# A change to a kernel

A Trainium2 kernel in raw Bass. Each change is traced through the code before it is run; then its result is given, and at the end why.

## The inputs

The reference program's inputs, by name, type and shape:

~~~text
x: float32 [8, 256, 256]
ctx_512: float32 [8, 120, 128]
L0_xattn_Wq: float32 [256, 256]
L0_xattn_bq: float32 [256]
L0_xattn_Wk: float32 [128, 256]
L0_xattn_bk: float32 [256]
L0_xattn_Wv: float32 [128, 256]
L0_xattn_bv: float32 [256]
L0_xattn_Wo: float32 [256, 256]
L0_xattn_bo: float32 [256]
L0_ffn_w_gate: float32 [1024, 256]
L0_ffn_w_up: float32 [1024, 256]
L0_ffn_w_down: float32 [256, 1024]
L1_xattn_ln1_g: float32 [256]
L1_xattn_ln1_b: float32 [256]
L1_xattn_ln2_g: float32 [256]
L1_xattn_ln2_b: float32 [256]
L1_xattn_a1_wq: float32 [16, 256, 32]
L1_xattn_a1_wk: float32 [16, 256, 32]
L1_xattn_a1_wv: float32 [16, 256, 32]
L1_xattn_a1_li1_w: float32 [512, 256]
L1_xattn_a1_li1_b: float32 [256]
L1_xattn_a1_lnx_g: float32 [256]
L1_xattn_a1_lnx_b: float32 [256]
L1_xattn_a1_lny_g: float32 [256]
L1_xattn_a1_lny_b: float32 [256]
L1_xattn_a1_ln3_g: float32 [256]
L1_xattn_a1_ln3_b: float32 [256]
L1_xattn_a1_li2_w: float32 [256, 1024]
L1_xattn_a1_li2_b: float32 [1024]
L1_xattn_a1_li3_w: float32 [1024, 256]
L1_xattn_a1_li3_b: float32 [256]
L1_xattn_a2_wq: float32 [16, 256, 32]
L1_xattn_a2_wk: float32 [16, 128, 32]
L1_xattn_a2_wv: float32 [16, 128, 32]
L1_xattn_a2_li1_w: float32 [512, 256]
L1_xattn_a2_li1_b: float32 [256]
L1_xattn_a2_lnx_g: float32 [256]
L1_xattn_a2_lnx_b: float32 [256]
L1_xattn_a2_lny_g: float32 [128]
L1_xattn_a2_lny_b: float32 [128]
L1_xattn_a2_ln3_g: float32 [256]
L1_xattn_a2_ln3_b: float32 [256]
L1_xattn_a2_li2_w: float32 [256, 1024]
L1_xattn_a2_li2_b: float32 [1024]
L1_xattn_a2_li3_w: float32 [1024, 256]
L1_xattn_a2_li3_b: float32 [256]
L1_ffn_W1: float32 [8, 256, 1024]
L1_ffn_W2: float32 [8, 1024, 256]
L1_ffn_Wg: float32 [256, 8]
L1_ffn_bg: float32 [8]
~~~

## The kernel

This version passes the check below. Parts that the changes do not touch are left out, as marked.

~~~python
from contextlib import ExitStack
import concourse.bass as bass
from concourse import mybir
F32 = mybir.dt.float32
BF16 = mybir.dt.bfloat16
F32R = mybir.dt.float32r
I32 = mybir.dt.int32
ALU = mybir.AluOpType
ACT = mybir.ActivationFunctionType
AX = mybir.AxisListType
P = 128
B, S, D = 8, 256, 256
# ... lines 13 to 18 left out
T = S // P
# ... lines 20 to 22 left out
TOKENS = B * S
NP = B // 2
PT_TILES = 2 * T
PS = 2 * S
# ... lines 27 to 35 left out
L0_UNITS, A1_UNITS, A2_UNITS = 2 * B, 4 * B, 2 * B
TOTAL_AT, ROUND_AT = 4, (6, 9, 12)
FIRST = {"L0": 0, "a1": L0_UNITS, "a2": L0_UNITS + A1_UNITS}
COUNT = {"L0": L0_UNITS, "a1": A1_UNITS, "a2": A2_UNITS}
def build(nc, ins, out):
    ctx = ExitStack()
    with ctx:
# ... lines 43 to 68 left out
        maxT = layer("maxT", [P, S], F32R)
# ... lines 70 to 76 left out
        r_a = layer("r_a", [P, 10432])
# ... lines 78 to 96 left out
        def view(region, at, shape, dt=F32):
# ... lines 98 to 134 left out
        PT_FIRST = view(r_a, 0, [4, 2 * S])
        PT_SECOND = {"L0": view(r_a, 6400, [4, 2 * S]), "a1": view(r_w, 3072, [4, 2 * S]), "a2": view(r_k, 0, [4, 2 * S])}
        PT_LATER = view(r_k, 0, [4, 2 * S])
        PM = view(r_a, 2048, [4, 2, P])
        MX = max_rows[:]
        OS = [view(r_a, 3328 + 1024 * k, [2, 2 * S]) for k in range(2)]
        TS = view(r_a, 5376, [2 * S])
        RT = [view(r_a, at, [2 * S]) for at in (5888, 2048)]
# ... lines 143 to 176 left out
        AM2, SC2, SU2 = 456, 458, 460
        def sa(at, n, rows=P):
            return small[0:rows, at:at + n]
        def li1_banks(p, a):
            return ps[:, 6:8, :] if a == "a2" and p == 1 else ps[:, 0:2, :]
        def q0_bank(p, m):
            return 2 + m if p + 1 < NP else (4, 7)[m]
        def last_rows(h):
            return ps[:, 4 + h, :].rearrange("p (m s) -> p m s", m=KC)
        def bank(h, b, n=1):
            return ps[:, 4 * h + b, :] if n == 1 else ps[:, 4 * h + b:4 * h + b + n, :]
        def row_bank(j, n=1):
            return ps[:, j, :] if n == 1 else ps[:, j:j + n, :]
        def key_bank(j, n=1):
# ... lines 191 to 198 stand in the diff
        FB = [view(r_a, 2 * INNER + D * k, [KC, P]) for k in range(2)]
        class Area:
            def __init__(self, region, at, end):
                self.region, self.at, self.end = region, at, end
            def take(self, words):
                self.at += words
                assert self.at <= self.end
                return self.region[:, self.at - words:self.at]
        area = Area(r_a, 2560, 3072)
        number = area.take(LATER * E).rearrange("p (u e) -> p u e", e=E)
        block_row, own_no = area.take(LATER), area.take(1)
        tile_row = area.take(TILES * LATER).rearrange("p (t b) -> p t b", t=TILES)
        area = Area(r_a, 6144, 6400)
        lane_no = area.take(P // 2).bitcast(BF16)
# ... lines 213 to 224 left out
                self.place, self.out_of = (wide_area.take(tiles * E).rearrange("p (t e) -> p t e", e=E) for _ in range(2))
                self.lanes = wide_area.take(tiles * P // 2).bitcast(BF16).rearrange("p (t l) -> p t l", t=tiles)
                self.counts = ps[:, 0 if first == 0 else 7, 0:(tiles + 1) * E]
                self.ids = ps[:, 1 if first == 0 else 7, 0:blocks]
        ps = ctx.enter_context(nc.psum_tensor("ps", [P, 8, 512], F32))
        area_w = Area(r_w, 0, 5120)
        ROUTES = [Route(0, EARLY, EARLY_TILES, area, Area(flat_max, 0, T * P), Area(r_a, 9472, 10432)),
                  Route(EARLY, LATER, TILES, area_w, area_w, area_w)]
        def first_weights(b):
            return (b + 2) % W1_BUFS
        NAMES = ["x_loaded0", "x_loaded1", "x_loaded2", "x_loaded3", "x0_half", "xh0_half", "ctx_loaded", "w0_loaded", "pv_loaded", "bv0_loaded", "bv_loaded",
                 "q_loaded0", "q_loaded1", "q_loaded2", "wo_loaded", "moe_loaded", "a1_loaded", "li_a1_loaded", "a2_loaded",
                 "ctx2_loaded", "li_a2_loaded", "x5_stored", "x5h_stored",
                 "const_ready", "masks_ready", "sel_ready", "pvT_done", "pv_ready", "bkm_ready", "vm_zeroed",
# ... lines 239 to 245 stand in the diff
                 "li1_done", "xb_ready", "yb_ready", "xh3_ready", "x3T_done", "ft3_ready", "xhq_ready", "xqT_done", "ftq_ready",
                 "r_done", "r_ready", "dn_done", "y_ready", "cxh_ready", "cyT_done", "cyT_ready", "d_lid_ready",
                 "x5_last_stored", "x5h_last_stored", "x5_half", "chosen", "x5_ready", "dn_half", "xh_half", "xT_half", "fq_half", "logits_done", "lg_ready", "x_pre_ready"]
        w2_loaded = ctx.enter_context(nc.semaphore("w2_loaded"))
        sem = {n: layer_sems.enter_context(nc.semaphore(n)) for n in NAMES}
        ENAMES = ["ids_ready", "counts_done", "route_chain", "slots_ready", "lanes_ready", "ids_done", "experts_known",
                  "xhatT_done", "feat_ready", "h_done", "gelu_done", "out_done", "z_ready"]
        es = {n: ctx.enter_context(nc.semaphore("e_" + n)) for n in ENAMES}
        w1_loaded = [ctx.enter_context(nc.semaphore(f"w1_loaded{k}")) for k in range(W1_BUFS)]
        rows_loaded = [ctx.enter_context(nc.semaphore(f"rows_loaded{k}")) for k in range(ROWS)]
        scattered = [ctx.enter_context(nc.semaphore(f"scattered{k}")) for k in range(2)]
        UNIT_OF, TOTAL = {}, L0_UNITS + A1_UNITS + A2_UNITS
        for a in ("L0", "a1", "a2"):
            per = COUNT[a] // B
            for i in range(COUNT[a]):
                UNIT_OF[FIRST[a] + i] = (a, i // per, i % per)
        def queries(n, j, x, t=None):
            a, b, m = UNIT_OF[n]
            q = (QT0 if a == "L0" else QT)[b // 2][32 * j:32 * j + 32]
            m = 2 * m + x if a == "a2" else m
            at = (b % 2) * S
            return q[:, m, at:at + S] if t is None else q[:, m, at + t * P:at + (t + 1) * P]
        def keys(n, j, x=None):
            a, b, m = UNIT_OF[n]
            if a == "L0":
                k = KM0[32 * j:32 * j + 32]
                return k[:, 2 * m:2 * m + 2, b, :] if x is None else k[:, 2 * m + x, b, :]
            if a == "a1":
                k = KT[b // 2][32 * j:32 * j + 32]
                at = (b % 2) * S
                return k[:, m, at:at + S] if x is None else k[:, m, at + (1 - x) * P:at + (2 - x) * P]
            return KT2[b // 2][32 * j:32 * j + 32, 2 * m + x, b % 2, :]
        def values(n, j, x):
            a, b, m = UNIT_OF[n]
            if a == "L0":
                return VM[0:KV, b, 4 * m + j, x, :]
            if a == "a1":
                return V1[b // 2][:, (b % 2) * T + 1 - x, (4 * m + j) * D1:(4 * m + j + 1) * D1]
            return V2[b][0:KV, (4 * (2 * m + x) + j) * D1:(4 * (2 * m + x) + j + 1) * D1]
        def attended_rows(n):
            a, b, m = UNIT_OF[n]
            q = slice((b % 2) * S, (b % 2 + 1) * S)
            if a == "a2":
                return QT[b // 2][:, 2 * m:2 * m + 2, q], OS[n % 2][:, 0, :].rearrange("p (x q) -> p x q", x=2), \
                    RT[n % 2].rearrange("p (x q) -> p x q", x=2)
            return (QT0 if a == "L0" else QT)[b // 2][:, m, q], OS[n % 2][:, 0, 0:S], RT[n % 2][:, 0:S]
        def weights_buf(n):
            a, b, m = UNIT_OF[n]
            if n % 2 == 0:
                return PT_FIRST
            return PT_LATER if a == "a1" and n - FIRST["a1"] > MOVED_AT else PT_SECOND[a]
        def nkeys(n):
            return P if UNIT_OF[n][0] == "a1" else KV
        def column(n, x):
            return slice(S * x, S * (x + 1)) if n is None or UNIT_OF[n][0] == "a1" else slice(PS_KV * x, PS_KV * (x + 1))
        with nc.Block() as block:
            @block.sync
            def _(sp):
# ... lines 304 to 313 left out
                for h, name in enumerate(("x0_half", "x_loaded0")):
                    load(name, X[0][:, 2 * h:2 * h + 2, :], x_rows[S * h:S * (h + 1), :].rearrange("(t q) n -> q t n", q=P))
# ... lines 316 to 344 left out
                sp.wait_ge(sem["pv_done"], FIRST["a1"] + MOVED_AT)
# ... lines 346 to 351 left out
                sp.wait_ge(sem["pv_done"], TOTAL)
# ... lines 353 to 388 left out
            def _(pool):
# ... lines 390 to 433 left out
                    pool.memset(half_ones[:, x, 16 * x:16 * x + 16], 1.0)
                pool.affine_select(out=strict[:], in_=strict[:], compare_op=ALU.is_gt, fill=0.0, base=0,
                                   pattern=[[1, P]], channel_multiplier=-1).then_inc(sem["const_ready"], 1)
                pool.wait_ge(sem["const_ready"], 3)
                pool.affine_select(out=own16[:], in_=own16[:], compare_op=ALU.is_gt, fill=0.0, base=16,
                                   pattern=[[16, 8]], channel_multiplier=-1)
                for x in range(2):
                    last = pool.affine_select(out=own_row[:, x, :], in_=own_row[:, x, :], compare_op=ALU.not_equal, fill=1.0,
                                              base=-2 * x - 1, pattern=[[-32, 4]], channel_multiplier=1)
                last.then_inc(sem["masks_ready"], 1)
                rstd(2)
                rstd(2)
                for p in range(1, NP):
                    rstd()
# ... lines 448 to 453 stand in the diff
                    if i < COUNT[a]:
                        pool.wait_ge(sem["max_ready"], FIRST[a] + i + 1)
                for i in range(L0_UNITS):
                    if i == L0_UNITS - 1:
                        rstd()
                    scaled(i, i + 1)
# ... lines 460 to 466 stand in the diff
                rstd(twice=True)
                rstd()
                rstd()
                rstd(twice=True)
                rstd()
                rstd(twice=True)
                rstd()
                rstd(twice=True)
                rstd()
                def causal(n, h):
                    pool.wait_ge(sem["exp_done"], 2 * n + (1 if h == 1 else 2))
                    for x in range(2):
                        q0 = S * x + (1 - x) * P
                        ins_ = pool.affine_select(out=PM[:, 2 * h:2 * h + 2, x, :], in_=weights_buf(n)[:, 2 * h:2 * h + 2, q0:q0 + P],
                                                  compare_op=ALU.is_gt, fill=0.0, base=0, pattern=[[0, 2], [-1, P]],
                                                  channel_multiplier=1)
                        ins_.then_inc(sem["pm_ready"], 1)
# ... lines 484 to 486 left out
                n0 = FIRST["a1"]
                for i in range(A1_UNITS):
                    if i >= 1:
                        pool.wait_ge(sem["pv_done"], n0 + i)
                    causal(n0 + i, 1)
                    causal(n0 + i, 0)
                    if i % 2 == 1:
                        pool.wait_ge(sem["c_xh_ready"], i // 8 + 1)
                        past_maxima("a1", i + 2)
# ... lines 496 to 498 left out
                def y_plus(p):
                    pool.wait_ge(sem["xb_ready"], p + 1)
                    pool.wait_ge(sem["xh3_ready"], p + 1)
                    link(pool.tensor_tensor(Y[p], Y[p], XB["a1"][p % 2], ALU.add))
                    pool.tensor_tensor(Y[p], Y[p], bv("L1_xattn_a1_li3_b"), ALU.add).then_inc(sem["yb_ready"], 1)
                pool.wait_ge(sem["d_lid_ready"], 1)
                for i in range(NP + 1):
                    if i < NP:
                        rstd()
                        y_plus(i)
                    if i >= 1:
                        rstd(twice=True)
                        rstd()
                for t in range(TILES):
                    if t == TILES - 1:
# ... lines 514 to 520 stand in the diff
                    pool.tensor_tensor(x_all[:, t, :], x_all[:, t, :], bvec[:, BC.index("L1_xattn_a2_li3_b"), :], ALU.add
                                       ).then_inc(sem["x_pre_ready"], 1)
                for i in range(NP + 1):
                    if i < NP:
                        if i >= 1:
                            rstd()
                        pool.wait_ge(sem["xb_ready"], NP + i + 1)
                        pool.wait_ge(sem["xh3_ready"], NP + i + 1)
                        pool.wait_ge(sem["x_pre_ready"], PT_TILES * (i + 1))
                        pool.tensor_tensor(X[i], X[i], XB["a2"][i % 2], ALU.add).then_inc(sem["yb_ready"], 1)
                    if 1 <= i < NP:
                        rstd()
                    if i == 1:
                        for o, pattern, base, step in ((number, [[P, LATER], [0, E]], 0, 0), (block_row, [[P, LATER]], 0, 0),
                                                       (lane_no, [[1, P]], 0, 0), (own_no, [[0, 1]], 0, 1),
                                                       (tile_row, [[P, TILES], [0, LATER]], -PAD_ID, 0)):
                            pool.iota(o, pattern=pattern, base=base, channel_multiplier=step,
# ... lines 538 to 570 left out
            def _(dve):
                chain = norms = 0
                def step(ins_):
                    nonlocal chain
                    ins_.then_inc(sem["dve_chain"], 1)
                    chain += 1
                    dve.wait_ge(sem["dve_chain"], chain)
                def stats(src, rows=P, tiles=PT_TILES):
# ... lines 579 to 583 left out
                    step(ins_)
# ... lines 585 to 598 left out
                def gained_mean(tmp, src, k, n):
# ... lines 600 to 603 left out
                    step(ins_)
                def gained_root(tmp, dst, k, n):
# ... lines 606 to 609 left out
                    step(ins_)
# ... lines 611 to 620 left out
                step(dve.tensor_reduce(sel_col[:], own_row[:], AX.X, ALU.add))
# ... lines 622 to 653 left out
                def maxima(n):
# ... lines 655 to 657 left out
                    for done, j, count in ((2, 2, 2), (4, 0, 2)):
                        dve.wait_ge(sem["s_done"], 4 * n + done)
                        src = row_bank(j, count)
                        src = src.rearrange("p j (s k) -> p j s k", s=2) if pp == 1 else \
                            src[:, :, 0:4 * KV].rearrange("p j (s k) -> p j s k", s=4)
                        ins_ = dve.tensor_reduce(nm.rearrange("p (j s) -> p j s", j=4)[:, j:j + count, :], src, AX.X, ALU.max, negate=True)
                        if j == 2:
                            ins_.then_inc(sem["half_max"], 1)
                    dve.wait_ge(sem["half_max"], n + 1)
                    step(ins_)
                    nm = nm.rearrange("p (j t s) -> p t j s", t=T, j=4)
                    m = MX.rearrange("p t (j s e) -> p t j s e", j=4, e=2)
                    high, low = m[:, :, :, 0:pp, 0], m[:, :, :, 0:pp, 1]
                    step(dve.tensor_copy(high.bitcast(F32R), nm))
                    dve.tensor_tensor(low, nm, high, ALU.subtract).then_inc(sem["max_ready"], 1)
                def normalise(n):
# ... lines 674 to 681 stand in the diff
                        spread_reciprocals(n)
                def spread_reciprocals(n):
                    a = UNIT_OF[n][0]
                    w = 2 * S if a == "a2" else S
                    d = 16 if a == "L0" else 32
                    rec = sa(RS, w // d).rearrange("p (k o) -> p k o", o=1).to_broadcast([P, w // d, d])
                    if a == "a1":
                        step(dve.transpose(RT[0][:, 0:w], rec))
                    else:
                        if n >= 2:
                            dve.wait_ge(sem["oT_ready"], n - 1)
                        dve.transpose(RT[n % 2][:, 0:w], rec).then_inc(sem["rt_ready"], 1)
                def finish(n):
# ... lines 695 to 707 stand in the diff
                            dve.wait_ge(sem["wtot_done"], 1)
                            dve.tensor_scalar(mean_w[:], row_bank(0)[:, 0:3], 1.0 / (INNER * D), EPS, ALU.mult, ALU.max
# ... lines 710 to 726 stand in the diff
                        dve.wait_ge(sem["bv_loaded"], 16 * (len(BC) - 1))
                        for n1, n3 in (("a1_li1_b", "a1_li3_b"), ("a2_li1_b", "a2_li3_b")):
                            n1, n3 = (bvec[:, BC.index("L1_xattn_" + n), :] for n in (n1, n3))
                            ins_ = dve.tensor_tensor(n3, n3, n1, ALU.subtract)
                        ins_.then_inc(sem["d_lid_ready"], 1)
                    if i in ROUND_AT:
                        k = ROUND_AT.index(i)
                        dve.wait_ge(sem["scaled"], k + 1)
                        dve.tensor_scalar(raw[k], raw[k], MAGIC + 1.0, MAGIC - 1.0, ALU.min, ALU.max).then_inc(sem["rounded"], 1)
                def quant_scales(src, am, su, sc):
                    step(dve.tensor_reduce(am, src, AX.X, ALU.max, apply_absolute_value=True))
                    step(dve.tensor_scalar(su, am, EPS, 1.0 / 127.0, ALU.max, ALU.mult))
                    step(dve.reciprocal(sc, su))
                def attended_sum(p):
# ... lines 741 to 748 left out
                def front_apply(p, k):
                    step(apply(XHB, X[p], k))
# ... lines 751 to 754 left out
                def front_quant(p):
                    for t in range(PT_TILES):
                        ins_ = dve.tensor_scalar(XHB[:, t, :], XHB[:, t, :], sa(SC + t, 1), MAGIC, ALU.mult, ALU.add)
                    step(ins_)
# ... lines 759 to 794 left out
                attention("L0", rounding, front_first)
# ... lines 796 to 912 left out
                def context(i):
                    nonlocal norms, kc
                    if i in CTX_STATS:
# ... lines 916 to 922 left out
                        step(ins_)
# ... lines 924 to 954 left out
                def choose(p):
# ... lines 956 to 964 left out
                    step(dve.tensor_reduce(sa(LMX, PT_TILES), lg, AX.X, ALU.max))
                    step(dve.tensor_tensor(eq, lg, mx, ALU.is_lt))
                    step(dve.scalar_tensor_tensor(lg, eq, float(E), eb, ALU.mult, ALU.add))
                    step(dve.tensor_reduce(sa(IDX, PT_TILES), lg, AX.X, ALU.min))
# ... lines 969 to 1080 left out
            def _(act):
# ... lines 1082 to 1084 left out
                act.activation(view(r_q, 0, [4096]).rearrange("p (a n) -> p a n", n=P),
                               onesf[:].rearrange("p (o n) -> p o n", o=1).to_broadcast([P, 32, P]), ACT.Copy, scale=0.0
                               ).then_inc(sem["vm_zeroed"], 1)
                for p in range(NP):
                    act.wait_ge(sem["ctxT_done"], p + 1)
                    act.activation(CTT[:, PS_KV * p:PS_KV * (p + 1)], ps[:, 4, 0:PS_KV], ACT.Copy).then_inc(sem["ctxT_ready"], 1)
                    act.wait_ge(sem["xT_done"], p + 1)
                    act.activation(FTA[p % 2], ps[:, 0:2, :], ACT.Copy).then_inc(sem["ft_ready"], 1)
                    if p == 0:
                        act.wait_ge(sem["pvT_done"], 1)
                        act.activation(pvec[:], ps[:, 7, 0:ncol], ACT.Copy).then_inc(sem["pv_ready"], 1)
# ... lines 1096 to 1105 left out
                    for m in range(KC):
                        act.wait_ge(sem["q0_done"], KC * p + m + 1)
                        ins_ = act.activation(QT0[p][:, m, :], ps[:, q0_bank(p, m), :], ACT.Identity, bias=pv("L0_xattn_bq", m), scale=1.0)
                    ins_.then_inc(sem["q0_ready"], 1)
                def max_copy(n):
                    act.wait_ge(sem["maxT_done"], n + 1)
                    act.activation(maxT[:], max_bank()[:, 0:S], ACT.Copy).then_inc(sem["maxT_ready"], 1)
                def exponentials(n):
                    nk = nkeys(n)
                    scale = float(D0) ** -0.5 if UNIT_OF[n][0] == "L0" else float(D1) ** -0.5
                    for h in (1, 0):
                        act.wait_ge(sem[f"z_done{h}"], 2 * n + 2)
                        act.activation(weights_buf(n)[0:nk, 2 * h:2 * h + 2, :], key_bank(2 * h, 2)[0:nk], ACT.Exp, scale=scale
                                       ).then_inc(sem["exp_done"], 1)
# ... lines 1120 to 1131 stand in the diff
                            max_copy(FIRST[a] + i)
                            exponentials(FIRST[a] + i)
                        if i >= 1:
                            out_copy(FIRST[a] + i - 1)
                        between(i)
                def ternary(i):
                    if i < 3:
                        act.wait_ge(sem[f"q_loaded{i}"], 16)
                        act.activation(tern[i], raw[i], ACT.Abs, accum_out=asum[:, i:i + 1]).then_inc(sem["wsum_ready"], 1)
                    if i + 1 in ROUND_AT:
                        k = ROUND_AT.index(i + 1)
                        act.wait_ge(sem["scale_ready"], 1)
                        act.activation(raw[k], raw[k], ACT.Identity, bias=magic[:], scale=scale_w[:, k:k + 1]).then_inc(sem["scaled"], 1)
                    if i - 1 in ROUND_AT:
# ... lines 1146 to 1148 left out
                attention("L0", ternary)
                def weights_copy(k):
                    act.wait_ge(sem["ternT_done"], k + 1)
                    for i in range(KC):
                        rows = ps[:, TERN_BANK[k] + i, :].bitcast(BF16)
                        if k < 2:
                            ins_ = act.activation((wgT, wuT)[k][:, i, :], rows, ACT.Copy)
                        else:
                            ins_ = act.activation(wdT[:, :, i * P:(i + 1) * P], rows.rearrange("p (i o) -> p i o", i=HC), ACT.Copy)
                        ins_.then_inc(sem["ternT_ready"], 1)
                def input_copy(p):
                    act.wait_ge(sem["n1T_done"], p + 1)
                    act.activation(N1T, ps[:, 3 if p == 0 else 5, :].bitcast(BF16).rearrange("p (c s) -> p c s", c=KC), ACT.Copy
# ... lines 1162 to 1172 left out
                def whole_copy(p, i):
# ... lines 1174 to 1177 left out
                    act.activation(N2T[g % 2], ps[:, 5, :].bitcast(BF16).rearrange("p (c s) -> p c s", c=HC), ACT.Copy
# ... lines 1179 to 1189 left out
                def project_copy(p, k):
                    act.wait_ge(sem["c_done"], 12 * p + k + 1)
                    act.activation((QT, KT, V1)[k // 4][p][:, k % 4, :], ps[:, 6 + (12 * p + k) % 2, :], ACT.Copy).then_inc(sem["c_ready"], 1)
# ... lines 1193 to 1196 left out
                act.wait_ge(sem["oT_ready"], L0_UNITS)
# ... lines 1198 to 1329 left out
                def ff_inputs(p, at, a):
                    act.wait_ge(sem["x3T_done"], at + p + 1)
                    if p == 0:
                        act.wait_ge(sem["oT_ready"], FIRST[a] + COUNT[a])
# ... lines 1334 to 1343 left out
                def keys_copies(p):
                    for h in range(2):
                        src = piece_ready()
                        act.activation(KT2[p][:, 2 * h:2 * h + 2, :, :],
                                       src[:, 0:2 * PS_KV].rearrange("p (m b k) -> p m b k", m=2, b=2), ACT.Copy
                                       ).then_inc(sem["r_ready"], 1)
                def values_copies(p):
                    for b in range(2):
                        src = piece_ready()
                        act.activation(V2[2 * p + b][0:KV, :], src[0:KV, :], ACT.Copy).then_inc(sem["r_ready"], 1)
# ... lines 1354 to 1357 left out
                for i in range(1, NP + 2):
# ... lines 1359 to 1366 left out
                    if i >= 2:
                        for m in range(4):
                            src = piece_ready()
                            act.activation(QT[i - 2][:, m, :], src, ACT.Copy).then_inc(sem["r_ready"], 1)
# ... lines 1371 to 1377 left out
                for i in range(1, NP + 1):
                    ff_inputs(i - 1, NP, "a2")
                    hidden("a2", range(HC if i < NP else 3))
                    if i >= 2:
                        act.wait_ge(sem["xqT_done"], NP + i - 1)
                        act.activation(FTQ, ps[:, 2:4, :], ACT.Copy).then_inc(sem["ftq_ready"], 1)
                hidden("a2", range(3, HC))
                table(ACT.Gelu_apprx_tanh)
                def features(b):
# ... lines 1387 to 1389 left out
                    act.activation(FB[b % 2].rearrange("p c s -> p (c s)"), ps[:, 6, 0:KC * P], ACT.Copy
# ... lines 1391 to 1398 left out
                def last_copy(h):
# ... lines 1400 to 1402 left out
                    act.activation(FTQ[:, :, S * h:S * (h + 1)], last_rows(h), ACT.Copy).then_inc(sem["fq_half"], 1)
# ... lines 1404 to 1414 left out
            def _(pe):
# ... lines 1416 to 1463 left out
                def scores_of(n, strips, t):
                    a = UNIT_OF[n][0]
                    for j in strips:
                        o = row_bank(j)
                        if a == "a2":
                            for x in range(2):
                                at = 2 * KV * t + KV * x
                                ins_ = pe.matmul(o[:, at:at + KV], queries(n, j, x, t), keys(n, j, x), start=True, stop=True,
                                                 tile_position=(32 * j, 0))
                        else:
                            ins_ = pe.matmul(o[:, column(n, t)], queries(n, j, 0, t), keys(n, j), start=True, stop=True,
                                             tile_position=(32 * j, 0))
                        if t == 1:
                            ins_.then_inc(sem["s_done"], 1)
                def scores(n):
# ... lines 1479 to 1492 stand in the diff
                def max_transposes(n):
                    pe.wait_ge(sem["max_ready"], n + 1)
                    if n > FIRST[UNIT_OF[n][0]]:
                        pe.wait_ge(sem["exp_done"], 2 * (n - 1) + 1)
                    for t in range(T):
                        ins_ = pe.transpose(max_bank()[:, t * P:(t + 1) * P], MX[:, t, :], ident[:])
                    ins_.then_inc(sem["maxT_done"], 1)
                def key_scores(n, strips, x):
                    nk = nkeys(n)
                    for j in strips:
                        pe.matmul(key_bank(j)[0:nk, column(None, x)], keys(n, j, x), queries(n, j, x), start=(x == 0), stop=False,
                                  tile_position=(32 * j, 0))
                def shifts(n):
                    nk = nkeys(n)
                    for x in range(2):
                        for j in (2, 3, 0, 1):
                            ins_ = pe.matmul(key_bank(j)[0:nk, column(None, x)],
                                             sel[32 * j:32 * j + 32, 0 if UNIT_OF[n][0] == "a1" else x, 0:nk],
# ... lines 1511 to 1513 left out
                def keys_and_shifts(n):
                    if n > FIRST[UNIT_OF[n][0]]:
                        pe.wait_ge(sem["exp_done"], 2 * n)
                    key_scores(n, (0, 1), 0)
                    pe.wait_ge(sem["maxT_ready"], n + 1)
                    key_scores(n, (2, 3), 0)
                    key_scores(n, (2, 3, 0, 1), 1)
                    shifts(n)
                def weights_total():
                    pe.wait_ge(sem["wsum_ready"], 3)
                    pe.matmul(row_bank(0)[:, 0:3], onesf[:], asum[:], start=True, stop=True).then_inc(sem["wtot_done"], 1)
                    pe.wait_ge(sem["wtot_used"], 1)
                def weights_of(n, j, x):
                    return weights_buf(n)[0:nkeys(n), j, S * x:S * (x + 1)]
# ... lines 1528 to 1578 stand in the diff
                    for n in range(n0 - 1, n1):
                        if n + 1 < n1:
                            max_transposes(n + 1)
                        if n + 1 == TOTAL_AT:
                            weights_total()
                        if n + 2 < n1:
                            scores(n + 2)
                        if n == n0 - 1:
                            banks_free()
                        if n + 1 < n1:
                            keys_and_shifts(n + 1)
                        if n == n1 - 1:
                            following()
                        if n >= n0:
                            sums_and_values(n)
                def project_rows(o, src, w, chunks, tiles=range(PT_TILES)):
                    for t in tiles:
                        for c in range(chunks):
                            ins_ = pe.matmul(o[:, t // 2, (t % 2) * D:(t % 2 + 1) * D], src[:, c, t * P:(t + 1) * P], w[:, c, :],
                                             start=(c == 0), stop=(c == chunks - 1))
                    return ins_
                def output(p):
                    if p == 0:
                        pe.wait_ge(sem["wo_loaded"], 16)
                    elif p == 1:
                        pe.wait_ge(sem["wo_used"], 1)
                    else:
                        pe.wait_ge(sem["ternT_ready"], 6)
                    pe.wait_ge(sem["oT_ready"], 4 * p + 4)
# ... lines 1608 to 1613 stand in the diff
                        pe.wait_ge(sem["ternT_ready"], 2)
                    o = ps[:, 3 if p == 0 else 5, :].bitcast(BF16)
                    for m in range(KC):
                        for t in range(PT_TILES):
                            ins_ = pe.transpose(o[:, m * PS + t * P:m * PS + (t + 1) * P], N1[:, t, m * P:(m + 1) * P], identb[:])
                    ins_.then_inc(sem["n1T_done"], 1)
                def gate_up(p, i, j):
                    g = PT_TILES * p + i
                    if i == 0 and j == 0:
                        pe.wait_ge(sem["n1T_ready"], p + 1)
                    if g >= 1:
                        pe.wait_ge(sem["hh_done"], 2 * g + j - 1)
                    for k, w in enumerate((wgT, wuT)):
                        for c in range(KC):
                            ins_ = pe.matmul(bank(0, 2 * j + k), N1T[:, c, i * P:(i + 1) * P], w[:, c, j * 512:(j + 1) * 512],
# ... lines 1629 to 1680 left out
                attention("L0", first_banks_free, lambda: output(0))
# ... lines 1682 to 1696 left out
                        pe.wait_ge(sem["c_fty_ready"], p + 1)
                    if n >= 2:
                        pe.wait_ge(sem["c_ready"], n - 1)
                    for c in range(KC):
                        if k < 8:
                            w, x = (W1["wq"], FTX) if k < 4 else (W1["wk"], FTY)
                            ins_ = pe.matmul(o, w[:, c, m * P:(m + 1) * P], x[:, c, :], start=(c == 0), stop=(c == KC - 1))
                        else:
                            ins_ = pe.matmul(o, FTY[:, c, m * P:(m + 1) * P], W1["wv"][:, c, :], start=(c == 0), stop=(c == KC - 1))
                    ins_.then_inc(sem["c_done"], 1)
                ternary_transposes(0)
                output(1)
                ternary_transposes(1)
                input_transposes(0)
# ... lines 1711 to 1716 stand in the diff
                gate_up(0, 1, 1)
                output(2)
                gate_up(0, 2, 0)
                gate_up(0, 2, 1)
                hidden_transposes(0, 0)
                down(0, 0)
                gate_up(0, 3, 0)
                hidden_transposes(0, 1)
                gate_up(0, 3, 1)
                hidden_transposes(0, 2)
                down(0, 1)
                input_transposes(1)
                gate_up(1, 0, 0)
                gate_up(1, 0, 1)
# ... lines 1731 to 1831 left out
                scores(FIRST["a1"])
# ... lines 1833 to 1844 left out
                    if pieces >= 2:
                        pe.wait_ge(sem["r_ready"], pieces - 1)
                    pieces += 1
                    return ps[:, 4 + (pieces - 1) % 2, :]
                def attended(p, a, tiles=range(PT_TILES)):
                    at = 0 if a == "a1" else NP
                    per = COUNT[a] // NP
                    if at + p >= 1 and not (a == "a2" and p == 1):
                        pe.wait_ge(sem["xb_ready"], at + p)
                    pe.wait_ge(sem["oT_ready"], FIRST[a] + per * (p + 1))
                    ins_ = project_rows(li1_banks(p, a), QT[p], LI[a]["li1"], HD // P, tiles)
                    if tiles[-1] == PT_TILES - 1:
                        ins_.then_inc(sem["li1_done"], 1)
                def ff_transposes(p, a):
# ... lines 1859 to 1864 stand in the diff
                    for m in ms:
                        o = piece()
                        for c in range(KC):
                            ins_ = pe.matmul(o, LI[a]["li2"][:, c, m * P:(m + 1) * P], FT3[:, c, :], start=(c == 0), stop=(c == KC - 1))
                        ins_.then_inc(sem["r_done"], 1)
                def ff_down(p, a, tiles=range(PT_TILES)):
                    if tiles[0] == 0:
                        if p >= 1:
                            pe.wait_ge(sem["y_ready" if a == "a1" else "x5_ready"], p)
                        elif a == "a2":
                            pe.wait_ge(sem["xb_ready"], NP + 2)
                    pe.wait_ge(sem["r_ready"], hidden_at[a, p])
                    ins_ = project_rows(ps[:, 6:8, :], HT, LI[a]["li3"], HC, tiles)
                    if tiles[-1] == PT_TILES - 1:
# ... lines 1879 to 1910 left out
                for i in range(1, NP + 2):
# ... lines 1912 to 1925 left out
                    if i >= 2:
                        pe.wait_ge(sem["ftq_ready"], i - 1)
                        if i == NP + 1:
                            pe.wait_ge(sem["xb_ready"], NP)
                            pe.wait_ge(sem["r_ready"], pieces)
                            scores(FIRST["a2"])
# ... lines 1932 to 2040 left out
                ff_down(NP - 1, "a2", range(0, 2)).then_inc(sem["dn_half"], 1)
# ... lines 2042 to 2072 left out
def kernel(**inputs):
# ... lines 2074 to 2083 left out
    out = nc.dram_tensor("out_0", (B, S, D), F32, kind="ExternalOutput").ap()
# ... lines 2085 to 2087 left out
~~~

## The check

Each version is built for the chip and then run in the instruction-level simulator with its race detector on. The run must end, and the outputs must be finite and agree with the reference within bounds. A version can fail by a data race, a semaphore race, a deadlock, NaN or inf, wrong values, a read of memory that it has not written, or a refusal by the build. The simulator fills memory that was never written with NaN and refuses most reads of bytes that still belong to an earlier tile.

## Change 1, to the kernel above

~~~diff
--- before.py
+++ after.py
@@ -191,8 +191,14 @@
             return ps[:, 4 + j, :] if n == 1 else ps[:, 4 + j:4 + j + n, :]
         def max_bank():
             return key_bank(2)
-        def out_bank(n, x):
-            return row_bank(2 + x if UNIT_OF[n][0] == "a2" else 2).rearrange("p (k q) -> p k q", k=2)
+        def out_width(n):
+            return 2 * S if UNIT_OF[n][0] == "a2" else S
+        def values_bank(n, x):
+            at = S * x if UNIT_OF[n][0] == "a2" else 0
+            return row_bank(2)[:, at:at + S]
+        def sums_bank(n, x):
+            at = S * x if UNIT_OF[n][0] == "a2" else 0
+            return row_bank(3)[:, at:at + S]
         flat_bvec = bvec[:].rearrange("p k n -> p (k n)")
         RB = [flat_bvec[:, 2 * D * k:2 * D * (k + 1)] for k in range(4)] + [view(r_a, 6400 + 2 * D * k, [2 * D]) for k in range(4)]
         HB = [view(r_a, INNER * k, [HC, P]) for k in range(2)]
@@ -239,7 +245,7 @@
                  "dve_chain", "pool_chain", "var_ready", "rstd_ready",
                  "ctxT_done", "ctxT_ready", "kv0_done", "km_ready", "vm_ready", "xh_ready", "xT_done", "ft_ready", "q0_done", "q0_ready",
                  "wsum_ready", "wtot_done", "wtot_used", "scale_ready", "scaled", "rounded", "tern_ready", "ternT_done", "ternT_ready",
-                 "s_done", "half_max", "max_ready", "maxT_done", "maxT_ready", "z_done0", "z_done1", "exp_done", "pm_ready", "pv_half", "pv_done", "os_half", "os_ready", "rt_ready", "oT_ready",
+                 "s_done", "half_max", "max_ready", "maxT_done", "maxT_ready", "z_done0", "z_done1", "exp_done", "pm_ready", "pv_done", "sums_read", "os_ready", "rt_ready", "oT_ready",
                  "xbo_ready", "wo_done", "wo_used", "n1_ready", "n1T_done", "n1T_ready", "gu_done", "silu_done", "hh_done",
                  "hq_ready", "n2_ready", "n2T_done", "n2T_ready", "dn0_done", "x3_ready",
                  "c_xh_ready", "c_xT_done", "c_ftx_ready", "c_fty_ready", "c_done", "c_ready", "y_li1_ready",
@@ -448,6 +454,7 @@
                 pool.wait_ge(sem["bv_loaded"], 16 * (len(BC) - 1))
                 def scaled(n, count):
                     pool.wait_ge(sem["rt_ready"], count)
+                    pool.wait_ge(sem["os_ready"], n + 1)
                     dst, o, r = attended_rows(n)
                     pool.tensor_tensor(dst, o, r, ALU.mult).then_inc(sem["oT_ready"], 1)
                 def past_maxima(a, i):
@@ -460,7 +467,7 @@
                     if i in (3, 7, 11, 13):
                         p = (3, 7, 11, 13).index(i)
                         pool.wait_ge(sem["xh_ready"], p + 1)
-                        past_maxima("L0", i + 4)
+                        past_maxima("L0", i + 3)
                         pool.tensor_tensor(X[p], X[p], bv("L0_xattn_bo"), ALU.add).then_inc(sem["xbo_ready"], 1)
                 rstd()
                 rstd()
@@ -514,7 +521,7 @@
                         rstd()
                     scaled(FIRST["a2"] + t, L0_UNITS + t + 1)
                     pool.wait_ge(sem["xhq_ready"], t // PT_TILES + 1)
-                    past_maxima("a2", t + 4)
+                    past_maxima("a2", t + 3)
                     add_li1(t, "a2")
                     pool.wait_ge(sem["y_li1_ready"], TILES + t + 1)
                     link(pool.tensor_tensor(x_all[:, t, :], x_all[:, t, :], y_all[:, t, :], ALU.add))
@@ -674,8 +681,9 @@
                     a = UNIT_OF[n][0]
                     w = 2 * S if a == "a2" else S
                     d = 16 if a == "L0" else 32
-                    dve.wait_ge(sem["os_ready"], n + 1)
-                    step(dve.transpose(TS[:, 0:w], OS[n % 2][:, 1, 0:w]))
+                    dve.wait_ge(sem["pv_done"], n + 1)
+                    dve.transpose(TS[:, 0:w], row_bank(3)[:, 0:w]).then_inc(sem["sums_read"], 1)
+                    dve.wait_ge(sem["sums_read"], n + 1)
                     rec = sa(RS, w // d)
                     step(dve.reciprocal(rec, TS[:, 0:w].rearrange("p (k d) -> p k d", d=d)[:, :, 0]))
                     if a != "a2":
@@ -695,13 +703,14 @@
                     a = UNIT_OF[n][0]
                     if a == "a1":
                         dst, o, _ = attended_rows(n)
+                        dve.wait_ge(sem["os_ready"], n + 1)
                         dve.tensor_tensor(dst, o, RT[0][:, 0:S], ALU.mult).then_inc(sem["oT_ready"], 1)
                     if a == "a2":
                         spread_reciprocals(n)
                         dve.wait_ge(sem["rt_ready"], L0_UNITS + n - FIRST["a2"] + 1)
                 def attention(a, between, following):
                     count = COUNT[a]
-                    for i in range(count + (4 if a == "a1" else 3)):
+                    for i in range(count + 2):
                         if i < count:
                             maxima(FIRST[a] + i)
                         if FIRST[a] + i == TOTAL_AT:
@@ -710,17 +719,12 @@
                                               ).then_inc(sem["wtot_used"], 1)
                             dve.wait_ge(sem["wtot_used"], 1)
                             dve.reciprocal(scale_w[:], mean_w[:]).then_inc(sem["scale_ready"], 1)
-                        if a == "a1" and i >= 4:
-                            finish(FIRST[a] + i - 4)
-                        if a == "a1" and i <= count:
-                            between(i)
-                        if 3 <= i < count + 3:
-                            normalise(FIRST[a] + i - 3)
-                            if a == "a2":
-                                finish(FIRST[a] + i - 3)
-                        if i == count + 1:
+                        if i >= 2:
+                            normalise(FIRST[a] + i - 2)
+                            finish(FIRST[a] + i - 2)
+                        if i == count:
                             following()
-                        if a != "a1" and i <= count:
+                        if i <= count:
                             between(i)
                 def rounding(i):
                     if i == 0:
@@ -1120,12 +1124,9 @@
                 def out_copy(n):
                     if n >= 2:
                         act.wait_ge(sem["oT_ready"], n - 1)
-                    if UNIT_OF[n][0] == "a2":
-                        act.wait_ge(sem["pv_half"], n - FIRST["a2"] + 1)
-                        act.activation(OS[n % 2][:, :, 0:S], out_bank(n, 0), ACT.Copy).then_inc(sem["os_half"], 1)
-                    x = 1 if UNIT_OF[n][0] == "a2" else 0
+                    w = out_width(n)
                     act.wait_ge(sem["pv_done"], n + 1)
-                    act.activation(OS[n % 2][:, :, S * x:S * (x + 1)], out_bank(n, x), ACT.Copy).then_inc(sem["os_ready"], 1)
+                    act.activation(OS[n % 2][:, 0, 0:w], row_bank(2)[:, 0:w], ACT.Copy).then_inc(sem["os_ready"], 1)
                 def attention(a, between):
                     for i in range(COUNT[a] + 1):
                         if i < COUNT[a]:
@@ -1479,14 +1480,10 @@
                     a = UNIT_OF[n][0]
                     scores_of(n, (0, 1), 0)
                     if n >= FIRST[a] + 3:
-                        if a == "a2":
-                            pe.wait_ge(sem["os_half"], n - 2 - FIRST[a])
-                            scores_of(n, (2,), 0)
-                            pe.wait_ge(sem["os_ready"], n - 2)
-                            scores_of(n, (3,), 0)
-                        else:
-                            pe.wait_ge(sem["os_ready"], n - 2)
-                            scores_of(n, (2, 3), 0)
+                        pe.wait_ge(sem["os_ready"], n - 2)
+                        scores_of(n, (2,), 0)
+                        pe.wait_ge(sem["sums_read"], n - 2)
+                        scores_of(n, (3,), 0)
                     else:
                         scores_of(n, (2, 3), 0)
                     scores_of(n, (2, 3, 0, 1), 1)
@@ -1528,51 +1525,38 @@
                 def sum_of(n, j, x):
                     a = UNIT_OF[n][0]
                     ones = half_ones[0:KV, x, :] if a == "L0" else onesf[0:nkeys(n), 0:32]
-                    pe.matmul(out_bank(n, x)[32 * j:32 * j + 32, 1, :], ones, weights_of(n, j, x),
+                    pe.matmul(sums_bank(n, x)[32 * j:32 * j + 32, :], ones, weights_of(n, j, x),
                               start=(a == "a2" or x == 0), stop=(a == "a2" or x == 1), tile_position=(0, 32 * j))
                 def causal_of(n, j, x, q0):
                     masked = q0 == P * (1 - x)
                     p = PM[:, j, x, :] if masked else weights_of(n, j, x)[:, q0:q0 + P]
-                    return pe.matmul(out_bank(n, x)[32 * j:32 * j + 32, 0, q0:q0 + P], values(n, j, x), p, start=(x == 0),
+                    return pe.matmul(values_bank(n, x)[32 * j:32 * j + 32, q0:q0 + P], values(n, j, x), p, start=(x == 0),
                                      stop=masked, tile_position=(0, 32 * j))
                 def weighted(n, j, x):
                     a = UNIT_OF[n][0]
-                    return pe.matmul(out_bank(n, x)[32 * j:32 * j + 32, 0, :], values(n, j, x), weights_of(n, j, x),
+                    return pe.matmul(values_bank(n, x)[32 * j:32 * j + 32, :], values(n, j, x), weights_of(n, j, x),
                                      start=(a == "a2" or x == 0), stop=(a == "a2" or x == 1), tile_position=(0, 32 * j))
                 def sums_and_values(n):
                     a = UNIT_OF[n][0]
                     pe.wait_ge(sem["exp_done"], 2 * n + 2)
                     if n + 2 < FIRST[a] + COUNT[a]:
                         pe.wait_ge(sem["half_max"], n + 3)
-                    if a == "a2":
-                        for x in range(2):
-                            if n > FIRST[a]:
-                                if x == 0:
-                                    pe.wait_ge(sem["os_half"], n - FIRST[a])
-                                else:
-                                    pe.wait_ge(sem["os_ready"], n)
-                            for j in range(4):
-                                sum_of(n, j, x)
+                    if n > FIRST[a]:
+                        pe.wait_ge(sem["os_ready"], n)
+                        pe.wait_ge(sem["sums_read"], n)
+                    for x in range(2):
+                        for j in range(4):
+                            sum_of(n, j, x)
+                    if a == "a1":
+                        pe.wait_ge(sem["pm_ready"], 4 * (n - FIRST[a] + 1))
+                    for x in range(2):
+                        if a == "a1":
+                            for q0 in (P, 0)[x:]:
+                                for j in range(4):
+                                    ins_ = causal_of(n, j, x, q0)
+                        else:
                             for j in range(4):
                                 ins_ = weighted(n, j, x)
-                            if x == 0:
-                                ins_.then_inc(sem["pv_half"], 1)
-                    else:
-                        if n > FIRST[a]:
-                            pe.wait_ge(sem["os_ready"], n)
-                        for x in range(2):
-                            for j in range(4):
-                                sum_of(n, j, x)
-                        if a == "a1":
-                            pe.wait_ge(sem["pm_ready"], 4 * (n - FIRST[a] + 1))
-                        for x in range(2):
-                            if a == "a1":
-                                for q0 in (P, 0)[x:]:
-                                    for j in range(4):
-                                        ins_ = causal_of(n, j, x, q0)
-                            else:
-                                for j in range(4):
-                                    ins_ = weighted(n, j, x)
                     ins_.then_inc(sem["pv_done"], 1)
                 def attention(a, banks_free, following):
                     n0, n1 = FIRST[a], FIRST[a] + COUNT[a]
@@ -1608,6 +1592,8 @@
                     project_rows(wo_banks(p), QT0[p], wo0, KC).then_inc(sem["wo_done"], 1)
                 def input_transposes(p):
                     pe.wait_ge(sem["n1_ready"], p + 1)
+                    if p == 0:
+                        pe.wait_ge(sem["sums_read"], L0_UNITS)
                     if p >= 1:
                         pe.wait_ge(sem["n2T_ready"], PT_TILES * p - 1)
                     else:
@@ -1711,6 +1697,7 @@
                 pe.wait_ge(sem["wo_used"], 2)
                 gate_up(0, 0, 0)
                 pe.wait_ge(sem["os_ready"], L0_UNITS)
+                pe.wait_ge(sem["sums_read"], L0_UNITS)
                 gate_up(0, 0, 1)
                 ternary_transposes(2)
                 gate_up(0, 1, 0)
@@ -1859,6 +1846,7 @@
                     pe.wait_ge(sem["xh3_ready"], (0 if a == "a1" else NP) + p + 1)
                     if p == 0:
                         pe.wait_ge(sem["os_ready"], FIRST[a] + COUNT[a])
+                        pe.wait_ge(sem["sums_read"], FIRST[a] + COUNT[a])
                     transpose_rows(ps[:, 2:4, :], XH3[a]).then_inc(sem["x3T_done"], 1)
                 def up(p, a, ms=range(HC)):
                     pe.wait_ge(sem["ft3_ready"], (0 if a == "a1" else NP) + p + 1)
~~~

### Trace

1. Diff, hunk by hunk.
 - `out_bank` becomes `values_bank` (PSUM bank 2) and `sums_bank` (bank 3), with `x` at columns 256x for a2.
 - NAMES drops `pv_half` and `os_half`, and adds `sums_read`.
 - Pool `scaled` also waits `os_ready`; two `past_maxima` distances go from 4 to 3.
 - DVE `normalise` transposes bank 3 straight to `TS`.
 - DVE `finish` waits `os_ready` for a1.
 - DVE `attention` runs `count + 2` trips, with normalise and finish at lag 2, `following` at `i == count`, and `between` last.
 - ACT `out_copy` copies only bank 2 to `OS[n % 2][:, 0]`.
 - PE `scores` and `sums_and_values` wait on both readers.
 - `input_transposes(0)`, the point before `gate_up(0, 0, 1)`, and `ff_transposes` gain `sums_read` waits.

2. Bank layout and write flags. For L0 and a1, sums go to bank 3 columns 0:256, start at x=0, accumulate at x=1. Values go to bank 2. In a1 the x=0 matmuls are q0=128, then q0=0, both with start; the second clears the bits of that quadrant's bank. Only x=1, q0=0 follows without start, and it adds to columns 0:128, whose bits the x=0, q0=0 matmul has just set. Columns 128:256 keep data, as the Trainium skill's PSUM page says that the first-matmul flag clears bits and not data. For a2 every matmul starts and nothing accumulates, so x=1 at columns 256:512 leaves x=0 data standing. Layout and sums are sound.

3. Are all bytes read by the new transpose written? `row_bank(3)[:, 0:w]` has w=256 or 512. `sum_of` writes partitions 32j..32j+31 for j=0..3, columns 256x..256x+255 for a2. All 128 partitions and w columns are covered. The input is fp32 in PSUM, the output fp32 in SBUF; it is one tensor input, and VectorE may read PSUM. The 32-by-32 blocks divide 128 and w. `TS` holds the same ordering as the former copy of the sums row did, x then q, so the `[:, :, 0]` picks stay right.

4. Same-engine order of `TS`. `.then_inc(sem["sums_read"], 1)` precedes `dve.wait_ge(sem["sums_read"], n + 1)`, so the reciprocal sees finished bytes, which VectorE needs. The semaphore rises once per unit over all 64 units in order, by DVE only: unit 0 gives 1, unit 16 gives 17, unit 63 gives 64. No second incrementer exists in the printed lines.

5. Can PE overwrite bank 3 while DVE reads it? Take PE trip n=5 of L0. `scores(7)` writes strips 2 and 3 after `os_ready >= 5` and `sums_read >= 5`, so unit 4 is consumed by both readers. `sums_and_values(5)` waits `half_max >= 8`, so maxima(7) has read banks 2 and 3, and also `os_ready >= 5`, `sums_read >= 5`. Next, `scores(8)` waits 6 on both, so unit 5 is out. At the first unit of a phase `scores(n0+2)` precedes `sums_and_values(n0)` and needs no such wait; `scores(n0+3)` is the first with it. While ACT reads bank 2, DVE reads bank 3; the next maxima of these banks needs scores that waited for both. No collision is left here.

6. Does the lag of 2 close a cycle? DVE trip i does maxima(i), then normalise(i-2), which needs `pv_done >= i-1`. For i=7 that is unit 5. PE issues `sums_and_values(5)` after `half_max >= 8`, from maxima(7), already done. `scores(7)` needed `sums_read` of unit 4, given in DVE trip 6. `keys_and_shifts(6)` needs exp of unit 5 and the copy of unit 6's maxima; ACT reaches them after `out_copy(4)`. Everything points backwards. At trip i=2, `sums_and_values(0)` needs `half_max >= 3`, met. At the last, i=17, unit 15 needs no further maxima.

7. Does the shorter `past_maxima` matter? Pool at i=3 has done scaled(3), then waits `max_ready >= 7`, maxima(6). DVE before that performs normalise(3), whose wait is `oT_ready >= 2`. Met. At i=15, `i < COUNT[a]` fails and there is no wait. In a2 the same numbers hold with offset 48; `spread_reciprocals(n)` asks `oT_ready >= n-1` and Pool is at least that far.

8. a1: Pool keeps `past_maxima("a1", i + 2)`. At i=1 it waits for maxima(unit 3), on DVE trip 3, before normalise(1). Trip 2's normalise(0) needs `pv_done` of unit 0, hence `pm_ready >= 4`, from causal(0), done. Scores(3) needs `sums_read` of unit 0, from DVE trip 2. No cycle. `finish(n)` follows with `os_ready >= n+1`; ACT gives it after exponentials(n+1), which need maxima(n+1) only. ACT's own `oT_ready >= n-1` asks finish(n-2), a trip that is past.

9. Is `OS` safe? ACT rewrites `OS[n % 2]` after unit n-2's product. Pool's read now waits `os_ready >= n+1`, needed because `rt_ready` no longer implies the ACT copy. The a1 product has the same wait. `RT[0]` in a1 is written with `step` before `finish` reads it, and the next write comes after intervening steps.

10. Who else touches bank 3 after a phase? `input_transposes(0)` writes bank 3 and waits `sums_read >= 16`. `gate_up(0, 0, 1)` writes banks 2 and 3 and waits both. `ff_transposes` writes 2:4 and waits both at p=0, at 48 and 64. `attended(0, ...)` uses 0:2, `piece` 4 and 5. `gate_up(0, 0, 0)` uses 0 and 1. `wo_banks` and `TERN_BANK` are left out; output(0) runs ahead of unit 15's sums, so its banks stay unchecked.

11. Does the wait in `input_transposes(0)` hang? DVE gives 16 on trip 17, after `following()` on trip 16. `following` was already between normalise(14) and normalise(15). Pool's `rstd()` before scaled(15) is fed by it, and scaled(15) needs trip 17, in line. A hang needs `front_first` to wait on something PE issues after these transposes; the body is left out, and the printed `front_apply` and `front_quant` show no such wait.

12. One more ordering: `following()` at `i == count` now precedes `between(count)`. For L0, `rounding(16)` matches neither 0 nor ROUND_AT, so it does nothing in the printed lines. For a1, `context(32)` hangs on CTX_STATS, left out; `context(i)` also moved behind normalise(i-2). A Pool wait at trip k for context(k+3) would hang, since normalise(k+1) needs causal(k+1). The deciding lines are not printed.

13. Weighing: the riskiest new access is DVE's direct read of bank 3 against PE's next scores and sums; `pe.wait_ge(sem["sums_read"], n - 2)` and `pe.wait_ge(sem["sums_read"], n)` close it. What remains is a possible hang through the moved a1 context work, or an unseen bank 3 user. Neither is shown by printed lines, so the forecast is a pass.

Verdict before the run: it passes the check (chance of passing: 77 in 100).

### Result

The version passed the check. It also gave the right result on a Trainium2 chip.

## Why change 1 passed

A near version failed with a data race:

~~~text
RaceCondition: Single-core race (core 0)
READ(r_a) without proper synchronization with prior op WRITE(r_a) which is Activation instruction #42, but this READ is only synchronized with Activation instructions through #39.
Prior Instruction I-3850 : ACT Activation wait:S[pv_done]>=1 out=[dt.float32@r_a_set+3328:[[10432, 128], [1, 256]]] in=[dt.float32@ps_set+1024:[[4096, 128], [1, 256]], 0, 1, 0] func=ActivationFunctionType.Copy  update:S[os_ready]++1
[cut]
~~~

From that version to this one:

~~~diff
--- before.py
+++ after.py
@@ -455,4 +455,5 @@
                 def scaled(n, count):
                     pool.wait_ge(sem["rt_ready"], count)
+                    pool.wait_ge(sem["os_ready"], n + 1)
                     dst, o, r = attended_rows(n)
                     pool.tensor_tensor(dst, o, r, ALU.mult).then_inc(sem["oT_ready"], 1)
~~~

The easiest place to break is Pool's product in `scaled`. It reads `OS[n % 2]`, which ACT writes in `out_copy`. In the kernel before the change DVE waited `os_ready` and transposed the sums out of `OS`, so `rt_ready` also proved that the ACT copy had ended. Here DVE waits `pv_done` and reads `row_bank(3)` itself. ACT and DVE now both start from `pv_done`, and `rt_ready` says nothing of ACT's copy. The line `pool.wait_ge(sem["os_ready"], n + 1)` restores the order.

The near version lacks only that line. Its message names the write: wait `pv_done>=1`, output at `r_a` 3328 (`OS[0]`), input at `ps` 1024 (bank 2), update of `os_ready`. That is unit 0's `out_copy`, Activation #42, and the read was ordered only through #39. The reader is not named; likely it is Pool's `tensor_tensor` for unit 0. For a1 the matching wait is the `os_ready` line in `finish`. The new bank 3 read is held by the `sums_read` waits in `scores` and `sums_and_values`.

The rule comes from the code and the message: a semaphore orders only what its incrementer had itself done or waited for. The Trainium skill's architecture page agrees that engines synchronise only through semaphores.

The trace in hindsight. The forecast was right. Step 9 decided it: `rt_ready` "no longer implies the ACT copy", closed by Pool's `os_ready` wait; step 5 closes bank 3. Step 13 ranked the bank 3 read riskiest; the run shown failed at the `OS` read instead.

Step 6 is false in "ACT reaches them after `out_copy(4)`": exponentials(5) comes before `out_copy(4)` in ACT's trip 5, and only `max_copy(6)` follows it. Step 7 is false in "At i=15, `i < COUNT[a]` fails": the calls are at i = 3, 7, 11, 13, and it fails at 13, where 13 + 3 = 16. Step 8 is false in "which need maxima(n+1) only": exponentials(n+1) wait for `keys_and_shifts(n+1)`, which waits for unit n's exponentials and, in PE's order, follows `scores(n+2)` with its `os_ready` and `sums_read` waits for unit n-1. Those waits also point backwards, so its finding of no cycle stands.

Steps 10, 11 and 12 left `wo_banks`, `front_first` and `CTX_STATS` to unprinted lines. The pass settles them for the checker's run: no race or hang was met there.

To carry over. When a consumer on one engine stops reading a buffer that another engine fills, check every later reader that relied on its semaphore to cover that fill, and look for a direct wait on the filler at each one.
